# A change to a kernel

A Trainium2 kernel in Tile for eight cores. Each change is traced through the code before it is run; then its result is given, and at the end why.

## The reference

~~~python
import numpy as np
import jax
import jax.numpy as jnp
def _softmax(x, axis=-1):
    return jax.nn.softmax(x, axis=axis)
def _gelu(x):
    return jax.nn.gelu(x, approximate=True)
def _silu(x):
    return jax.nn.silu(x)
def _sigmoid(x):
    return jax.nn.sigmoid(x)
def _layernorm(x, axis=-1, eps=1e-05):
    m = jnp.mean(x, axis=axis, keepdims=True)
    v = jnp.var(x, axis=axis, keepdims=True)
    return (x - m) / jnp.sqrt(v + eps)
def _scatter_add(tgt, idx, src, axis=0):
    return tgt.at[idx].add(src)
def _segment_sum(src, seg, n):
    return jax.ops.segment_sum(src, seg, n)
kernel_name = 'mk_prb_d1_jaxref_r4_0bb327'
def setup_float32(seed: int=0):
    np.random.seed(seed)
    _w = jnp.asarray
    def _L0_attn_setup():
        import jax, jax.numpy as jnp
        import numpy as np
        H = 16
        SEG = 512
        DIL = 8
        BLOCK_M = 64
        key = jax.random.key(0)
        k1, k2, k3 = jax.random.split(key, 3)
        B, M, D = (2, 2048, 256)
        x = jax.random.normal(k1, (B, M, D), dtype=jnp.float32)
        Wqkv = jax.random.normal(k2, (3 * D, D), dtype=jnp.float32) * 0.02
        Wout = jax.random.normal(k3, (D, D), dtype=jnp.float32) * 0.02
        return {'x': x, 'Wqkv': Wqkv, 'Wout': Wout}
    _L0_attn_in = _L0_attn_setup()
    def _L0_ffn_setup():
        import jax, jax.numpy as jnp
        import numpy as np
        HIDDEN = 256
        INTER = 1024
        key = jax.random.key(0)
        k1, k2, k3, k4, k5 = jax.random.split(key, 5)
        hidden_states = jax.random.normal(k1, (4, 512, HIDDEN), dtype=jnp.float32)
        W1 = jax.random.normal(k2, (HIDDEN, INTER), dtype=jnp.float32) * (1.0 / np.sqrt(HIDDEN))
        b1 = jax.random.normal(k3, (INTER,), dtype=jnp.float32) * 0.02
        W2 = jax.random.normal(k4, (INTER, HIDDEN), dtype=jnp.float32) * (1.0 / np.sqrt(INTER))
        b2 = jax.random.normal(k5, (HIDDEN,), dtype=jnp.float32) * 0.02
        return {'hidden_states': hidden_states, 'W1': W1, 'b1': b1, 'W2': W2, 'b2': b2}
    _L0_ffn_in = _L0_ffn_setup()
    _d = {'L0_attn_x': _L0_attn_in['x'], 'L0_attn_Wqkv': _L0_attn_in['Wqkv'], 'L0_attn_Wout': _L0_attn_in['Wout'], 'L0_ffn_W1': _L0_ffn_in['W1'], 'L0_ffn_b1': _L0_ffn_in['b1'], 'L0_ffn_W2': _L0_ffn_in['W2'], 'L0_ffn_b2': _L0_ffn_in['b2']}
    _x0 = _d['L0_attn_x']
    _d['L0_attn_x'] = jax.random.normal(jax.random.fold_in(jax.random.key(0), 1), (16, 1024, 256), dtype=_x0.dtype)
    del _x0
    return _d
def reference_float32(L0_attn_x, L0_attn_Wqkv, L0_attn_Wout, L0_ffn_W1, L0_ffn_b1, L0_ffn_W2, L0_ffn_b2):
    def _L0_attn_ref(x, Wqkv, Wout):
        import jax, jax.numpy as jnp
        import numpy as np
        H = 16
        SEG = 512
        DIL = 8
        BLOCK_M = 64
        B, M, D = x.shape
        hd = D // H
        scale = hd ** (-0.5)
        S = M // SEG
        Kn = SEG // DIL
        nb = SEG // BLOCK_M
        qkv = jnp.einsum('bmd,ed->bme', x, Wqkv).reshape(B, M, 3, H, hd)
        qkv = jnp.transpose(qkv, (2, 0, 3, 1, 4))
        q, k, v = (qkv[0] * scale, qkv[1], qkv[2])
        q4 = q.reshape(B, H, S, SEG, hd)
        k4 = k.reshape(B, H, S, SEG, hd)[:, :, :, ::DIL]
        v4 = v.reshape(B, H, S, SEG, hd)[:, :, :, ::DIL]
        scores = jnp.einsum('bhspd,bhskd->bhspk', q4, k4)
        scores = scores.reshape(B, H, S, nb, BLOCK_M, Kn)
        c = jnp.max(scores, axis=4, keepdims=True)
        w = jnp.exp(scores - c)
        den = jnp.sum(w, axis=-1) + 1e-10
        num = jnp.einsum('bhsnmk,bhskd->bhsnmd', w, v4)
        out = num / den[..., None]
        out = out.reshape(B, H, M, hd)
        out = jnp.transpose(out, (0, 2, 1, 3)).reshape(B, M, D)
        return jnp.einsum('bmd,ed->bme', out, Wout)
    def _L0_ffn_ref(hidden_states, W1, b1, W2, b2):
        import jax, jax.numpy as jnp
        import numpy as np
        HIDDEN = 256
        INTER = 1024
        h = jax.nn.relu(jnp.einsum('bsh,hi->bsi', hidden_states, W1) + b1)
        return jnp.einsum('bsi,ih->bsh', h, W2) + b2
    x = L0_attn_x
    xn = _layernorm(x, axis=-1)
    x = x + _L0_attn_ref(xn, L0_attn_Wqkv, L0_attn_Wout) + _L0_ffn_ref(xn, L0_ffn_W1, L0_ffn_b1, L0_ffn_W2, L0_ffn_b2)
    return x
_drawn_inputs = setup_float32
def setup_float32(seed=0):
    import zlib
    import numpy as np
    out = dict(_drawn_inputs(seed))
    spreads = {}
    factors = {'L0_attn_Wqkv': 5.357, 'L0_attn_Wout': 5.332, 'L0_ffn_b1': 4.93, 'L0_ffn_b2': 3.541}
    for name, (base, spread) in spreads.items():
        noise = np.random.default_rng([zlib.crc32(name.encode()), seed]).standard_normal(out[name].shape)
        drawn = base * np.exp(spread * noise) if base else spread * noise
        out[name] = jnp.asarray(drawn.astype(out[name].dtype))
    for name, factor in factors.items():
        out[name] = (out[name] * factor).astype(out[name].dtype)
    return out
def setup_inputs():
    return {k: jnp.asarray(v).astype(jnp.bfloat16) for k, v in setup_float32(0).items()}
def reference(**inputs):
    out = reference_float32(**{k: v.astype(jnp.float32) for k, v in inputs.items()})
    return jax.tree.map(lambda v: v.astype(jnp.bfloat16), out)
~~~

## The kernel

This version passes the check below.

~~~python
import numpy as np
import ml_dtypes
import concourse.bass as bass
import concourse.tile as tile
from concourse import mybir
from concourse.libnrt import ArmIdentity, get_dma_mask_from_physical
BF = mybir.dt.bfloat16
F32 = mybir.dt.float32
ACT = mybir.ActivationFunctionType
ALU = mybir.AluOpType
AX = mybir.AxisListType
NSEG = 4
NJ = 4
D = 256
INTER = 1024
PA = {ArmIdentity(k, n=128).logical: ArmIdentity(k, n=128).pa for k in range(128)}
ORDER = """
vbd:G warm:A bn_0_0:D bn_0_2:D rs_0_0:A xn_0_0:G wqt_1:P xn_0_1:D rs_0_2:A wqt_0:P xn_0_2:D
wqe_1:A xn_0_3:D bn_1_0:D xt_0:P wqe_0:A b1t:P xte_0:A bn_2_0:D b1e:A rs_1_0:A kk_0:P qq_0_0:P
kke_0:A xn_1_3:G f1_0_0:P qqe_0_0:A f1_0_3:P f1e_0_0:A xn_1_0:D f1_0_2:P xn_1_2:D xn_1_1:G
bn_3_0:D rs_2_0:A f1_0_7:P f1e_0_3:A sc_0_0_1:P f1e_0_2:A xn_2_3:G sc_0_0_0:P xt_1:P f1e_0_7:A
mx_0_0_0:D qq_0_1:P xte_1:A rd_2_1:G f1_0_5:P xn_2_0:G f1_0_6:P xn_2_1:D f1e_0_5:A mx_0_0_1:D
qq_1_1:P qqe_0_1:A f1_1_2:P xn_2_2:G f1e_0_6:A sb_0_0_0:D f1_1_7:P qqe_1_1:A f1_1_6:P f1e_1_2:A
rs_3_0:G sb_0_0_1:D xt_2:P f1e_1_6:A sc_0_1_1:P xte_2:A rd_1_0:G vv_1:P mx_0_1_1:D sc_0_1_0:P
rd_0_2:G vve_1:A kk_1:P f1_2_0:P f1e_1_7:A xn_3_1:G mx_0_1_0:D f1_1_1:P kke_1:A f1e_2_0:A kk_2:P
qq_1_0:P f1e_1_1:A sb_0_1_1:D rd_0_0:G f1_2_2:P qqe_1_0:A rd_2_0:G f1_2_1:P f1e_2_2:A sb_0_1_0:D
kb_1:G f1_0_1:P f1e_2_1:A qq_2_1:P xn_3_3:G ex_0_0_1:A f1e_0_1:D sc_1_0_0:P sc_1_0_1:P qqe_2_1:D
qq_2_0:P xn_3_2:G kke_2:A ex_0_0_0:A f1_1_0:P mx_1_0_1:D f1_0_4:P qqe_2_0:A rd_3_2:G f1_1_3:P
mx_1_0_0:D f1e_1_0:A xn_3_0:G f1_1_4:P f1e_0_4:A f1_2_5:P sb_1_0_1:D f1e_1_3:A kb_2:G f1_1_5:P
f1e_2_5:A xt_3:P rd_2_3:G sb_1_0_0:D f1e_1_5:A sc_1_1_0:P rd_1_3:G xte_3:A vv_0:P rd_1_2:G
vv_2:P mx_1_1_0:D sc_1_1_1:P vve_0:A rd_0_3:G ad_0_0:P vve_2:A an_0_0:P f1e_1_4:A rd_3_3:G
mx_1_1_1:D qq_3_0:P ln_0_0:A rd_3_0:G f1_3_5:P re_0_0:A sb_1_1_0:D rd_0_1:G f2_0_0:P ex_0_1_0:A
rd_1_1:G sb_1_1_1:D f2_0_1:P rd_3_1:G qqe_3_0:A ex_0_1_1:A rd_2_2:G kk_3:P nm_0_0:D sc_2_1_0:P
kke_3:A sc_2_1_1:P f1e_3_5:A mx_2_1_0:D ad_0_1:P kb_3:G an_0_1:P ln_0_1:A f2_0_2:P mx_2_1_1:D
re_0_1:A ex_1_1_1:A wot:P f2_0_3:P nm_0_1:D woe:A sb_2_1_1:D ex_1_1_0:A qq_3_1:P op_0_3:P
op_0_2:P sb_2_1_0:D qqe_3_1:A op_0_0:P op_0_1:P ex_1_0_0:A vv_3:P fi_0_1:D ad_1_1:P vve_3:A
sc_2_0_0:P fi_0_0:D ex_1_0_1:A sc_2_0_1:P f1_3_4:P mx_2_0_1:D f2_1_2:P ln_1_1:A f1e_3_4:A
mx_2_0_0:D f1_2_7:P ex_2_1_1:A f1_2_3:P sb_2_0_1:D f2_1_3:P f1e_2_3:A f1e_2_7:A sb_2_0_0:D
ad_1_0:P re_1_1:A an_1_1:P an_1_0:P ln_1_0:A sc_3_1_0:P nm_1_1:D re_1_0:A sc_3_1_1:P f1_2_6:P
mx_3_1_0:D ex_2_1_0:A f2_1_0:P ex_2_0_0:A nm_1_0:D f2_1_1:P mx_3_1_1:D f1e_2_6:A op_1_2:P
ex_2_0_1:A f1_3_3:P sb_3_1_0:D op_1_1:P op_1_3:P f1e_3_3:A f1_2_4:P fi_1_1:D op_1_0:P f1e_2_4:A
sb_3_1_1:D ad_2_1:P ad_2_0:P ln_2_1:A an_2_0:P sc_3_0_0:P ln_2_0:A fi_1_0:D sc_3_0_1:P an_2_1:P
re_2_0:A mx_3_0_1:D f2_2_0:P re_2_1:A ex_3_1_0:A nm_2_1:D f1_3_2:P f2_2_1:P nm_2_0:D ex_3_1_1:A
mx_3_0_0:D op_2_0:P f1e_3_2:A op_2_1:P f1_3_0:P fi_2_0:D f2_2_2:P f1e_3_0:A sb_3_0_1:D op_2_2:P
f2_2_3:P sb_3_0_0:D ex_3_0_1:A f1_3_6:P ex_3_0_0:A op_2_3:P f1_3_7:P fi_2_1:D f1e_3_6:A ad_3_0:P
f1e_3_7:D ad_3_1:P ln_3_0:A f1_3_1:P re_3_0:A an_3_1:P f1e_3_1:D ln_3_1:A an_3_0:P nm_3_0:D
re_3_1:A f2_3_2:P nm_3_1:D op_3_2:P f2_3_0:P fi_3_2:D op_3_0:P f2_3_1:P fi_3_0:D op_3_1:P
f2_3_3:P fi_3_1:D op_3_3:P fi_3_3:D
"""
PE_SUB = []
WARM = 8
def input_shard_spec():
    return {"L0_attn_x": (("core_a", "core_b", "hbm"), None, None)}
def kernel(tc, ins, outs):
    nc = tc.nc
    x, Wqkv, Wout = ins["L0_attn_x"], ins["L0_attn_Wqkv"], ins["L0_attn_Wout"]
    W1, b1, W2, b2 = ins["L0_ffn_W1"], ins["L0_ffn_b1"], ins["L0_ffn_W2"], ins["L0_ffn_b2"]
    out = outs[0]
    xv = x.rearrange("b t d -> (b t) d").rearrange("(s j p) d -> s p j d", s=NSEG, j=NJ, p=128)
    ov = out.rearrange("b t d -> (b t) d").rearrange(
        "(r s j p) d -> s j p r d", r=8, s=NSEG, j=NJ, p=128)
    ident_d = nc.inline_tensor(np.eye(128, dtype=ml_dtypes.bfloat16), name="ident_c")
    p = np.arange(128)
    mask_np = np.stack([((p // 16) % 2 == 0), ((p // 16) % 2 == 1)], axis=1).astype(np.float32)
    mask_d = nc.inline_tensor(mask_np, name="mask_c")
    with (
        tc.sbuf_pool(name="const", bufs=1) as cp,
        tc.sbuf_pool(name="persist", bufs=1) as pp,
        tc.sbuf_pool(name="work", bufs=2) as wp,
        tc.psum_pool(name="ps_sc", bufs=2) as ps_sc,
        tc.psum_pool(name="ps_p", bufs=4) as ps_p,
    ):
        xs = [pp.tile([128, NJ, D], BF, name=f"x{s}") for s in range(NSEG)]
        ident = cp.tile([128, 128], BF, name="ident")
        mask = cp.tile([128, 2], F32, name="mask")
        wqkv_raw = cp.tile([128, 6, D], BF, name="wqkv_raw")
        wout_raw = cp.tile([128, 2, D], BF, name="wout_raw")
        w1 = cp.tile([128, 2, INTER], BF, name="w1")
        w2 = cp.tile([128, 8, D], BF, name="w2")
        b1r = cp.tile([8, 128], BF, name="b1r")
        b2b = cp.tile([128, D], BF, name="b2b")
        wqkv_v = Wqkv.rearrange("(c p) d -> p c d", p=128)
        nc.sync.dma_start(out=xs[0][:, 0:2], in_=xv[0][:, 0:2])
        nc.scalar.dma_start(out=xs[0][:, 2:4], in_=xv[0][:, 2:4])
        nc.sync.dma_start(out=wqkv_raw[:], in_=wqkv_v)
        nc.scalar.dma_start(out=ident[:], in_=ident_d[:, :])
        nc.sync.dma_start(out=xs[1][:], in_=xv[1])
        nc.sync.dma_start(out=b1r[:], in_=b1.rearrange("(c p) -> c p", p=128))
        nc.sync.dma_start(out=mask[:], in_=mask_d[:, :])
        nc.sync.dma_start(out=w1[:], in_=W1.rearrange("(c p) i -> p c i", p=128))
        nc.sync.dma_start(out=xs[2][:], in_=xv[2])
        nc.sync.dma_start(out=xs[3][:], in_=xv[3])
        nc.sync.dma_start(out=wout_raw[:], in_=Wout.rearrange("(c p) d -> p c d", p=128))
        nc.sync.dma_start(out=w2[:], in_=W2.rearrange("(c p) d -> p c d", p=128))
        nc.sync.dma_start(out=b2b[:], in_=b2[:].partition_broadcast(128))
        vbd = pp.tile([128, NSEG, 8, 32], BF, name="vbd")
        wqkvT = cp.tile([128, 2, 3 * D], BF, name="wqkvT")
        woutT = cp.tile([128, 2, D], BF, name="woutT")
        b1T = cp.tile([128, 8], F32, name="b1T")
        rx = pp.tile([128, NSEG, 7, NJ, D], BF, name="rx")
        def per_seg(pool, shape, dt, name):
            return [pool.tile(shape, dt, name=f"{name}{s}") for s in range(NSEG)]
        sts = per_seg(pp, [128, NJ, 6], F32, "st")
        mvs = per_seg(pp, [128, NJ, 2], F32, "mv")
        lnvs = per_seg(pp, [128, NJ], F32, "lnv")
        rstds = per_seg(pp, [128, NJ], F32, "rstd")
        xns = per_seg(pp, [128, NJ, D], BF, "xn")
        xnTs = per_seg(pp, [128, 2, 512], BF, "xnT")
        qTs = per_seg(pp, [128, 2, 512], BF, "qT")
        kbds = per_seg(pp, [128, 2, 2, 64], BF, "kbd")
        xbs = per_seg(pp, [128, NJ, D], F32, "xb")
        hTs = per_seg(pp, [128, 8, 512], BF, "hT")
        atTs = qTs
        ofs = xns
        live = {}
        czs = [pp.tile([128, 4, 32], BF, name=f"cz{k}") for k in range(2)] if PE_SUB else []
        wz = xns[NSEG - 1][:].rearrange("p a b -> p (a b)")[:, 0:512]
        mhalf = cp.tile([128, NJ], F32, name="mhalf")
        eps_ln = cp.tile([128, 1], F32, name="eps_ln")
        eps_den = cp.tile([128, 1], F32, name="eps_den")
        onesbd = cp.tile([128, 32], BF, name="onesbd")
        ws = per_seg(pp, [128, 8, 512], BF, "w")
        sds = [pp.tile([128, 1024], BF, name=f"sd{k}") for k in range(4 if PE_SUB else 5)]
        sds.append(wqkv_raw[:].rearrange("p a b -> p (a b)")[:, 0:1024])
        n_sd = iter(range(1000))
        def wtile(s):
            return ws[s]
        E = mybir.EngineType
        by_letter = {"P": nc.tensor, "A": nc.scalar, "D": nc.vector, "G": nc.gpsimd}
        def bank(shape, dt):
            return ps_p.tile(shape, dt, name="p", tag="p")
        def copy(eng, dst, src):
            (nc.scalar.copy if eng is nc.scalar else nc.vector.tensor_copy)(dst, src)
        def xk(s, dc):
            return xnTs[s][:, dc].rearrange("p (k e) -> p k e", e=8)[:, :, 0]
        def u_warm(eng):
            nc.scalar.preload_act_table_set("natural_log_exp_and_others")
        def u_vbd(eng):
            nc.gpsimd.memset(vbd[:], 0.0)
            nc.gpsimd.memset(onesbd[:], 0.0)
            nc.gpsimd.memset(onesbd[0:64, 0:16], 1.0)
            nc.gpsimd.memset(onesbd[64:128, 16:32], 1.0)
            if PE_SUB:
                for cz in czs:
                    nc.gpsimd.memset(cz[:], 0.0)
        def u_wqt(eng, dc):
            pt = live["wq", dc] = bank([128, 768], BF)
            for ec in range(6):
                nc.tensor.transpose(pt[:, ec * 128:(ec + 1) * 128],
                                    wqkv_raw[:, ec, dc * 128:(dc + 1) * 128], ident[:])
        def u_wqe(eng, dc):
            copy(eng, wqkvT[:, dc, :], live["wq", dc][:])
        def u_b1t(eng):
            live["b1"] = bank([128, 8], BF)
            nc.tensor.transpose(live["b1"][:], b1r[:], ident[0:8, 0:8])
        def u_b1e(eng):
            copy(eng, b1T[:], live["b1"][:])
        def u_wot(eng):
            pt = live["wo"] = bank([128, 2, D], BF)
            for dc in range(2):
                for ec in range(2):
                    nc.tensor.transpose(pt[:, dc, ec * 128:(ec + 1) * 128],
                                        wout_raw[:, ec, dc * 128:(dc + 1) * 128], ident[:])
        def u_woe(eng):
            copy(eng, woutT[:], live["wo"][:])
        def u_bn(eng, s, a):
            b = a + 2 if s == 0 else NJ
            for j in range(a, b):
                nc.vector.bn_stats(sts[s][:, j, :], xs[s][:, j, :])
            for j in range(a, b):
                nc.vector.bn_aggr(mvs[s][:, j, :], sts[s][:, j, :])
        def u_rs(eng, s, a):
            b = a + 2 if s == 0 else NJ
            if eng is nc.scalar:
                nc.scalar.activation(lnvs[s][:, a:b], mvs[s][:, a:b, 1], ACT.Ln, bias=eps_ln[:])
                nc.scalar.activation(rstds[s][:, a:b], lnvs[s][:, a:b], ACT.Exp, scale=-0.5)
            else:
                nc.gpsimd.tensor_scalar(lnvs[s][:, a:b], mvs[s][:, a:b, 1], 1e-5, None, ALU.add)
                nc.gpsimd.tensor_tensor(rstds[s][:, a:b], lnvs[s][:, a:b], mhalf[:, a:b], ALU.pow)
        def u_xn(eng, s, j):
            eng.tensor_scalar(xns[s][:, j, :], xs[s][:, j, :], mvs[s][:, j, 0:1],
                              rstds[s][:, j:j + 1], ALU.subtract, ALU.mult)
        def u_rd(eng, s, j):
            nc.gpsimd.tensor_tensor(xbs[s][:, j, :], xs[s][:, j, :], b2b[:], ALU.add)
        def u_xt(eng, s):
            pt = live["xt", s] = bank([128, 2, 512], BF)
            for j in range(NJ):
                for dc in range(2):
                    nc.tensor.transpose(pt[:, dc, j * 128:(j + 1) * 128],
                                        xns[s][:, j, dc * 128:(dc + 1) * 128], ident[:])
        def u_xte(eng, s):
            copy(eng, xnTs[s][:], live["xt", s][:])
        def u_kk(eng, s):
            pk = live["kk", s] = bank([128, 2, 64], F32)
            for c in range(2):
                for dc in range(2):
                    nc.tensor.matmul(pk[:, c, :], wqkvT[:, dc, D + c * 128:D + (c + 1) * 128],
                                     xk(s, dc), start=(dc == 0), stop=(dc == 1))
        def u_kke(eng, s):
            pk = live["kk", s]
            if s > 0:
                kr = live["kr", s] = wp.tile([128, 2, 64], BF, name="kr")
                copy(eng, kr[:], pk[:])
                return
            for h2 in range(2):
                if eng is nc.scalar:
                    eng.activation(kbds[s][:, :, h2, :], pk[:], ACT.Copy, scale=mask[:, h2:h2 + 1])
                else:
                    eng.tensor_scalar(kbds[s][:, :, h2, :], pk[:], mask[:, h2:h2 + 1], None, ALU.mult)
        def u_kb(eng, s):
            nc.gpsimd.tensor_tensor(kbds[s][:], live["kr", s][:].unsqueeze(2).broadcast_to([128, 2, 2, 64]),
                                    mask[:].unsqueeze(1).unsqueeze(3).broadcast_to([128, 2, 2, 64]), ALU.mult)
        def u_qq(eng, s, c):
            pq = live["qq", s, c] = bank([128, 512], F32)
            for dc in range(2):
                nc.tensor.matmul(pq[:], wqkvT[:, dc, c * 128:(c + 1) * 128], xnTs[s][:, dc, :],
                                 start=(dc == 0), stop=(dc == 1))
        def u_qqe(eng, s, c):
            copy(eng, qTs[s][:, c, :], live["qq", s, c][:])
        def u_vv(eng, s):
            pv = live["vv", s] = bank([128, 8, 32], F32)
            for dc in range(2):
                for h2 in range(2):
                    nc.tensor.matmul(pv[64 * h2:64 * h2 + 64].rearrange("p a b -> p (a b)"), xk(s, dc),
                                     wqkvT[:, dc, 2 * D:3 * D], start=(dc == 0), stop=(dc == 1))
        def u_vve(eng, s):
            pv = live["vv", s]
            copy(eng, vbd[0:64, s, :, 0:16], pv[0:64, :, 0:16])
            copy(eng, vbd[64:128, s, :, 16:32], pv[64:128, :, 16:32])
        def blocks(sc):
            return sc[:].rearrange("p h (n m) -> p (h n) m", m=64)
        def u_sc(eng, s, c, h):
            sc = live["sc", s, c, h] = ps_sc.tile([128, 2, 512], F32, name="sc")
            for k in range(2):
                rows = slice(64 * h + 32 * k, 64 * h + 32 * k + 32)
                nc.tensor.matmul(sc[:, k, :], kbds[s][rows, c].rearrange("p a b -> p (a b)"),
                                 qTs[s][rows, c, :], start=True, stop=(s, c, h) not in PE_SUB)
        def u_mx(eng, s, c, h):
            if (s, c, h) in PE_SUB:
                cm = live["mx", s, c, h] = czs[PE_SUB.index((s, c, h)) % 2]
                dst = cm[:, 2 * h:2 * h + 2, 0:8]
                src = live["sc", s, c, h][:].rearrange("p h (n m) -> p h n m", m=64)
            else:
                cm = live["mx", s, c, h] = wp.tile([128, 16], F32, name="cm", bufs=4)
                dst, src = cm[:], blocks(live["sc", s, c, h])
            nc.vector.tensor_reduce(dst, src, AX.X, ALU.max)
        def u_ct(eng, s, c, h):
            pt = live["ct", s, c, h] = bank([128, 128], BF)
            nc.tensor.transpose(pt[:], live["mx", s, c, h][:].rearrange("p a b -> p (a b)"), ident[:])
        def u_cte(eng, s, c, h):
            cT = live["cT", s, c, h] = wp.tile([128, 128], BF, name="cT", bufs=2)
            rows = slice(64 * h, 64 * h + 64)
            copy(eng, cT[rows, :], live["ct", s, c, h][rows, :])
        def u_cs(eng, s, c, h):
            for k in range(2):
                rows = slice(64 * h + 32 * k, 64 * h + 32 * k + 32)
                nc.tensor.matmul(live["sc", s, c, h][:, k, :], live["cT", s, c, h][rows, :], ind[rows, :],
                                 start=False, stop=True)
        def u_sb(eng, s, c, h):
            sd = live["sb", s, c, h] = sds[next(n_sd) % len(sds)]
            nc.vector.tensor_tensor(sd[:, 0:1024].rearrange("p (n m) -> p n m", m=64), blocks(live["sc", s, c, h]),
                                    live["mx", s, c, h][:].unsqueeze(2).broadcast_to([128, 16, 64]),
                                    ALU.subtract)
        def u_ex(eng, s, c, h):
            g = c * 4 + 2 * h
            src = (live["sc", s, c, h][:].rearrange("p k m -> p (k m)") if (s, c, h) in PE_SUB
                   else live["sb", s, c, h][:, 0:1024])
            nc.scalar.activation(wtile(s)[:, g:g + 2, :].rearrange("p a b -> p (a b)"), src, ACT.Exp, scale=0.25)
        def u_an(eng, s, c):
            pn = live["an", s, c] = bank([128, 512], F32)
            for k in range(4):
                nc.tensor.matmul(pn[32 * k:32 * k + 32, :], vbd[:, s, 4 * c + k, :], wtile(s)[:, 4 * c + k, :],
                                 start=True, stop=True)
        def u_ad(eng, s, c):
            pd = live["ad", s, c] = bank([128, 512], F32)
            for k in range(4):
                nc.tensor.matmul(pd[32 * k:32 * k + 32, :], onesbd[:], wtile(s)[:, 4 * c + k, :],
                                 start=True, stop=True)
        def u_ln(eng, s, c):
            rec = live["re", s, c] = wp.tile([128, 512], F32, name="rec", bufs=3)
            nc.scalar.activation(rec[:], live["ad", s, c][:], ACT.Ln, bias=eps_den[:])
        def u_re(eng, s, c):
            rec = live["re", s, c]
            nc.scalar.activation(rec[:], rec[:], ACT.Exp, scale=-1.0)
        def u_nm(eng, s, c):
            nc.vector.tensor_tensor(atTs[s][:, c, :], live["an", s, c][:], live["re", s, c][:], ALU.mult)
        def u_f1(eng, s, i):
            ph = live["f1", s, i] = bank([128, 512], F32)
            for dc in range(2):
                nc.tensor.matmul(ph[:], w1[:, dc, i * 128:(i + 1) * 128], xnTs[s][:, dc, :],
                                 start=(dc == 0), stop=(dc == 1))
        def u_f1e(eng, s, i):
            ph = live["f1", s, i]
            if eng is nc.scalar:
                eng.activation(hTs[s][:, i, :], ph[:], ACT.Relu, bias=b1T[:, i:i + 1])
            else:
                eng.tensor_scalar(hTs[s][:, i, :], ph[:], b1T[:, i:i + 1], 0.0, ALU.add, ALU.max)
        def po(s, j):
            if s == NSEG - 1:
                return live["po", s, j // 2][:, j % 2, 0:D]
            return live["po", s, j // 2][:, j % 2, :]
        def u_f2(eng, s, j):
            if j % 2 == 0:
                live["po", s, j // 2] = (ps_sc.tile([128, 2, 512], F32, name="sc") if s == NSEG - 1
                                         else bank([128, 2, D], F32))
            for i in range(8):
                nc.tensor.matmul(po(s, j), hTs[s][:, i, j * 128:(j + 1) * 128], w2[:, i, :],
                                 start=(i == 0 and (s == NSEG - 1 or j % 2 == 0)), stop=False)
        def u_op(eng, s, j):
            last = s == NSEG - 1 or live.setdefault(("op", s, j // 2), j) != j
            for dc in range(2):
                nc.tensor.matmul(po(s, j), atTs[s][:, dc, j * 128:(j + 1) * 128], woutT[:, dc, :],
                                 start=False, stop=(dc == 1 and last))
        def u_fi(eng, s, j):
            if s == NSEG - 1:
                nc.vector.tensor_tensor(ofs[s][:, j, :], po(s, j), xbs[s][:, j, :], ALU.add)
            else:
                js = slice(j * 2, j * 2 + 2)
                nc.vector.tensor_tensor(ofs[s][:, js, :], live["po", s, j][:], xbs[s][:, js, :], ALU.add)
        units = {k[2:]: f for k, f in list(locals().items()) if k.startswith("u_")}
        done = []
        with tc.manual_schedule(engines={E.PE, E.Activation, E.DVE, E.Pool}):
            nc.vector.memset(wz, 0.0)
            nc.gpsimd.memset(mhalf[:], -0.5)
            nc.gpsimd.memset(eps_ln[:], 1e-5)
            nc.gpsimd.memset(eps_den[:], 1e-10)
            pz = ps_sc.tile([128, 2, 512], F32, name="sc")
            def keep_warm(n):
                for k in range(n):
                    nc.tensor.matmul(pz[:, k % 2, :], wz[:, 0:128], wz, start=True, stop=True)
            keep_warm(WARM)
            for unit in ORDER.split():
                name, letter = unit.split(":")
                kind, *idx = name.split("_")
                units[kind](by_letter[letter], *map(int, idx))
                if name == "xt_0":
                    keep_warm(3)
                if kind == "fi":
                    done.append(tuple(map(int, idx)))
        pieces = [(s, j, j + 1) if s == NSEG - 1 else (s, 2 * j, 2 * j + 2) for s, j in done]
        with tc.collective(replica_groups=[list(range(8))], shared_outs=[rx[:]], sems=len(pieces)) as cc:
            for arm in tc.SwitchCoreId([mybir.EngineType.Pool, mybir.EngineType.SP], n=128):
                r = arm.logical % 8
                base = arm.logical - r
                me = PA[arm.logical]
                if r == 0:
                    total = 0
                    for q in range(1, 8):
                        total += bin(get_dma_mask_from_physical(PA[base + q].phys, me.phys)).count("1")
                    cc.wait_entry_barrier(synchronizes=[rx[:]])
                    for k, (s, a, b) in enumerate(pieces):
                        for j in range(a, b):
                            nc.sync.dma_start(out=ov[s, j][:, 0], in_=ofs[s][:, j])
                        cc.wait_inc(cc.sems[k], total, acquire=[rx[:, s, :, a:b]])
                        for j in range(a, b):
                            nc.sync.dma_start(out=ov[s, j][:, 1:8], in_=rx[:, s, :, j])
                else:
                    dst = PA[base]
                    for k, (s, a, b) in enumerate(pieces):
                        cc.remote_dma(rx[:, s, r - 1, a:b], ofs[s][:, a:b], remote_sem=cc.sems[k],
                                      pid=dst.pnc, routing_id=dst.rid,
                                      dma_engine_mask=get_dma_mask_from_physical(me.phys, dst.phys))
~~~

## The check

Each version is built for the chip and then run in the instruction-level simulator with its race detector on. The run must end, and the outputs must be finite and agree with the reference within bounds. A version can fail by a data race, a semaphore race, a deadlock, NaN or inf, wrong values, a read of memory that it has not written, or a refusal by the build. The simulator fills memory that was never written with NaN and refuses most reads of bytes that still belong to an earlier tile. Tile gives a tile its slot at its first write; tiles of one tag take their slots in the order in which the code first writes them, while other ready work may be reordered; a deadlock over slots is found when the kernel is built. The race detector takes semaphore waits and drains, with what follows from them, as order. Queue order serves between TensorE's matmuls and transposes, except in the row-tile case below; on another engine it does not order a compute instruction's write after an earlier compute instruction's read, whatever the distance. It also counts as data races, when nothing orders them, two engines on one PSUM bank and 32-partition quadrant, reads included; two matmuls from different row tiles of one tiling mode into one bank and quadrant; and two Pool instructions in which different Q7 cores both read or both write the same 16 partitions, the cores being counted from each operand's start partition. A wait on an engine's compute instruction covers its earlier compute instructions. Most reads of SBUF or PSUM bytes last written under another tensor's name are refused, padding included.

## Change 1, to the kernel above

~~~diff
--- before.py
+++ after.py
@@ -15,40 +15,44 @@
 INTER = 1024
 PA = {ArmIdentity(k, n=128).logical: ArmIdentity(k, n=128).pa for k in range(128)}
 ORDER = """
-vbd:G warm:A bn_0_0:D bn_0_2:D rs_0_0:A xn_0_0:G wqt_1:P xn_0_1:D rs_0_2:A wqt_0:P xn_0_2:D
-wqe_1:A xn_0_3:D bn_1_0:D xt_0:P wqe_0:A b1t:P xte_0:A bn_2_0:D b1e:A rs_1_0:A kk_0:P qq_0_0:P
-kke_0:A xn_1_3:G f1_0_0:P qqe_0_0:A f1_0_3:P f1e_0_0:A xn_1_0:D f1_0_2:P xn_1_2:D xn_1_1:G
-bn_3_0:D rs_2_0:A f1_0_7:P f1e_0_3:A sc_0_0_1:P f1e_0_2:A xn_2_3:G sc_0_0_0:P xt_1:P f1e_0_7:A
-mx_0_0_0:D qq_0_1:P xte_1:A rd_2_1:G f1_0_5:P xn_2_0:G f1_0_6:P xn_2_1:D f1e_0_5:A mx_0_0_1:D
-qq_1_1:P qqe_0_1:A f1_1_2:P xn_2_2:G f1e_0_6:A sb_0_0_0:D f1_1_7:P qqe_1_1:A f1_1_6:P f1e_1_2:A
-rs_3_0:G sb_0_0_1:D xt_2:P f1e_1_6:A sc_0_1_1:P xte_2:A rd_1_0:G vv_1:P mx_0_1_1:D sc_0_1_0:P
-rd_0_2:G vve_1:A kk_1:P f1_2_0:P f1e_1_7:A xn_3_1:G mx_0_1_0:D f1_1_1:P kke_1:A f1e_2_0:A kk_2:P
-qq_1_0:P f1e_1_1:A sb_0_1_1:D rd_0_0:G f1_2_2:P qqe_1_0:A rd_2_0:G f1_2_1:P f1e_2_2:A sb_0_1_0:D
-kb_1:G f1_0_1:P f1e_2_1:A qq_2_1:P xn_3_3:G ex_0_0_1:A f1e_0_1:D sc_1_0_0:P sc_1_0_1:P qqe_2_1:D
-qq_2_0:P xn_3_2:G kke_2:A ex_0_0_0:A f1_1_0:P mx_1_0_1:D f1_0_4:P qqe_2_0:A rd_3_2:G f1_1_3:P
-mx_1_0_0:D f1e_1_0:A xn_3_0:G f1_1_4:P f1e_0_4:A f1_2_5:P sb_1_0_1:D f1e_1_3:A kb_2:G f1_1_5:P
-f1e_2_5:A xt_3:P rd_2_3:G sb_1_0_0:D f1e_1_5:A sc_1_1_0:P rd_1_3:G xte_3:A vv_0:P rd_1_2:G
-vv_2:P mx_1_1_0:D sc_1_1_1:P vve_0:A rd_0_3:G ad_0_0:P vve_2:A an_0_0:P f1e_1_4:A rd_3_3:G
-mx_1_1_1:D qq_3_0:P ln_0_0:A rd_3_0:G f1_3_5:P re_0_0:A sb_1_1_0:D rd_0_1:G f2_0_0:P ex_0_1_0:A
-rd_1_1:G sb_1_1_1:D f2_0_1:P rd_3_1:G qqe_3_0:A ex_0_1_1:A rd_2_2:G kk_3:P nm_0_0:D sc_2_1_0:P
-kke_3:A sc_2_1_1:P f1e_3_5:A mx_2_1_0:D ad_0_1:P kb_3:G an_0_1:P ln_0_1:A f2_0_2:P mx_2_1_1:D
-re_0_1:A ex_1_1_1:A wot:P f2_0_3:P nm_0_1:D woe:A sb_2_1_1:D ex_1_1_0:A qq_3_1:P op_0_3:P
-op_0_2:P sb_2_1_0:D qqe_3_1:A op_0_0:P op_0_1:P ex_1_0_0:A vv_3:P fi_0_1:D ad_1_1:P vve_3:A
-sc_2_0_0:P fi_0_0:D ex_1_0_1:A sc_2_0_1:P f1_3_4:P mx_2_0_1:D f2_1_2:P ln_1_1:A f1e_3_4:A
-mx_2_0_0:D f1_2_7:P ex_2_1_1:A f1_2_3:P sb_2_0_1:D f2_1_3:P f1e_2_3:A f1e_2_7:A sb_2_0_0:D
-ad_1_0:P re_1_1:A an_1_1:P an_1_0:P ln_1_0:A sc_3_1_0:P nm_1_1:D re_1_0:A sc_3_1_1:P f1_2_6:P
-mx_3_1_0:D ex_2_1_0:A f2_1_0:P ex_2_0_0:A nm_1_0:D f2_1_1:P mx_3_1_1:D f1e_2_6:A op_1_2:P
-ex_2_0_1:A f1_3_3:P sb_3_1_0:D op_1_1:P op_1_3:P f1e_3_3:A f1_2_4:P fi_1_1:D op_1_0:P f1e_2_4:A
-sb_3_1_1:D ad_2_1:P ad_2_0:P ln_2_1:A an_2_0:P sc_3_0_0:P ln_2_0:A fi_1_0:D sc_3_0_1:P an_2_1:P
-re_2_0:A mx_3_0_1:D f2_2_0:P re_2_1:A ex_3_1_0:A nm_2_1:D f1_3_2:P f2_2_1:P nm_2_0:D ex_3_1_1:A
-mx_3_0_0:D op_2_0:P f1e_3_2:A op_2_1:P f1_3_0:P fi_2_0:D f2_2_2:P f1e_3_0:A sb_3_0_1:D op_2_2:P
-f2_2_3:P sb_3_0_0:D ex_3_0_1:A f1_3_6:P ex_3_0_0:A op_2_3:P f1_3_7:P fi_2_1:D f1e_3_6:A ad_3_0:P
-f1e_3_7:D ad_3_1:P ln_3_0:A f1_3_1:P re_3_0:A an_3_1:P f1e_3_1:D ln_3_1:A an_3_0:P nm_3_0:D
-re_3_1:A f2_3_2:P nm_3_1:D op_3_2:P f2_3_0:P fi_3_2:D op_3_0:P f2_3_1:P fi_3_0:D op_3_1:P
-f2_3_3:P fi_3_1:D op_3_3:P fi_3_3:D
+vbd:G warm:A bn_0_0:D bn_0_2:D rs_0_0:A xn_0_0:G wqt_1:P xn_0_1:D rs_0_2:A wqt_0:P xn_0_3:D
+wqe_1:A xn_0_2:D bn_1_0:D xt_0:P wqe_0:A b1t:P xte_0:A b1e:D bn_2_0:D rs_1_0:A kk_0:P f1_0_7:P
+kke_0:A xn_1_1:G qq_0_1:P f1e_0_7:A qq_0_0:P xn_1_3:D qqe_0_1:A vv_0:P rs_2_0:G xn_1_2:D
+xn_1_0:D qqe_0_0:A f1_0_3:P bn_3_0:D vve_0:A xt_1:P f1e_0_3:A xn_2_2:G sc_0_1_1:P xte_1:A
+sc_0_0_0:P f1_0_0:P mx_0_0_0:D f1_0_4:P rd_2_1:G f1e_0_0:A f1_0_1:P xn_2_0:G f1e_0_4:A
+mx_0_1_1:D qq_1_0:P f1e_0_1:A f1_1_7:P xn_2_3:G qqe_1_0:A sb_0_0_0:D f1_0_2:P f1e_1_7:A kk_1:P
+f1_0_5:P f1e_0_2:A xn_2_1:G kke_1:D qq_1_1:P sb_0_1_1:D f1e_0_5:A sc_0_0_1:P qqe_1_1:A rd_2_0:G
+vv_1:P mx_0_0_1:D ex_0_0_0:A sc_0_1_0:P rd_3_0:G xt_2:P rs_3_0:G vve_1:A mx_0_1_0:D f1_0_6:P
+xte_2:A f1_1_4:P f1_1_0:P sb_0_0_1:D kb_1:G f1e_0_6:A f1_1_3:P xn_3_2:G f1e_1_4:A f1_1_5:P
+sb_0_1_0:D f1e_1_0:A qq_2_0:P f1e_1_5:A xn_3_1:G sc_1_1_0:P f1e_1_3:D ex_0_0_1:A sc_1_1_1:P
+wot:P mx_1_1_1:D f1_2_7:P xn_3_0:G qqe_2_0:A f1_1_6:P woe:A qq_2_1:P mx_1_1_0:D xn_3_3:G
+f1e_2_7:A f1_1_1:P f1e_1_6:A f1_2_1:P sb_1_1_1:D f1e_1_1:A rd_1_2:G xt_3:P qqe_2_1:A rd_1_3:G
+ad_0_0:P sb_1_1_0:D xte_3:A sc_1_0_1:P rd_0_3:G f1_1_2:P rd_3_2:G f1e_2_1:A mx_1_0_1:D
+sc_1_0_0:P rd_2_3:G f1e_1_2:A f1_2_0:P ln_0_0:A rd_3_3:G mx_1_0_0:D f2_0_0_0:P f1e_2_0:A
+rd_0_0:G kk_2:P qq_3_0:P kke_2:A sb_1_0_1:D rd_0_1:G ex_0_1_0:A f1_2_3:P qq_3_1:P kb_2:G
+f1e_2_3:A f2_0_1_0:P sb_1_0_0:D rd_0_2:G ex_0_1_1:A f2_0_1_1:P rd_1_0:G qqe_3_0:D sc_2_1_0:P
+rd_2_2:G qqe_3_1:A sc_2_0_1:P ad_0_1:P mx_2_1_0:D re_0_0:A an_0_1:P rd_1_1:G an_0_0:P ln_0_1:A
+rd_3_1:G f2_0_0_1:P nm_0_0:D ex_1_1_0:A f2_0_2_0:P mx_2_0_1:D f1_2_4:P re_0_1:A f2_0_3_0:P
+f1e_2_4:A nm_0_1:D f2_0_2_1:P ex_1_1_1:A sb_2_1_0:D f1_3_5:P op_0_2:P ex_1_0_0:A kk_3:P op_0_0:P
+sb_2_0_1:D op_0_1:P f2_0_3_1:P kke_3:A f1e_3_5:A op_0_3:P kb_3:G fi_0_0:D vv_2:P ex_1_0_1:A
+vv_3:P fi_0_1:D sc_2_0_0:P sc_2_1_1:P vve_3:A ad_1_1:P mx_2_0_0:D vve_2:A ad_1_0:P ln_1_1:A
+an_1_0:P an_1_1:P re_1_1:A mx_2_1_1:D f2_1_0_0:P ln_1_0:A f2_1_1_0:P re_1_0:A nm_1_1:D
+f2_1_0_1:P ex_2_0_1:A f1_3_2:P sb_2_0_0:D f2_1_1_1:P f1e_3_2:A f2_1_2_0:P sb_2_1_1:D ex_2_1_0:A
+f2_1_2_1:P sc_3_1_0:P ex_2_0_0:A nm_1_0:D sc_3_1_1:P f1_2_2:P mx_3_1_1:D f2_1_3_0:P f1e_2_2:A
+f1_2_6:P ex_2_1_1:A sb_3_1_1:D op_1_1:P f1_2_5:P f1e_2_6:A op_1_0:P op_1_2:P mx_3_1_0:D
+f1e_2_5:A op_1_3:P f1_3_1:P ex_3_1_1:A f2_1_3_1:P fi_1_0:D f2_2_2_0:P f1e_3_1:A sb_3_1_0:D
+ad_2_1:P ad_2_0:P ln_2_1:A fi_1_1:D sc_3_0_0:P sc_3_0_1:P ln_2_0:A an_2_1:P mx_3_0_0:D an_2_0:P
+re_2_0:A f2_2_0_0:P re_2_1:A nm_2_0:D f2_2_0_1:P ex_3_1_0:A f2_2_1_0:P nm_2_1:D f2_2_1_1:P
+sb_3_0_0:D op_2_0:P op_2_1:P ad_3_1:P fi_2_0:D f2_2_3_0:P ln_3_1:A mx_3_0_1:D op_2_2:P re_3_1:A
+f2_2_2_1:P ex_3_0_0:A f1_3_3:P sb_3_0_1:D f2_2_3_1:P f1e_3_3:A op_2_3:P f1_3_4:P fi_2_1:D
+ex_3_0_1:A f1_3_0:P f1e_3_4:D an_3_1:P f1e_3_0:A ad_3_0:P nm_3_1:D f1_3_6:P ln_3_0:A f1_3_7:P
+re_3_0:A f1e_3_6:D an_3_0:P f1e_3_7:A f2_3_2_0:P nm_3_0:D f2_3_2_1:P op_3_2:P f2_3_3_0:P
+fi_3_2:D op_3_3:P f2_3_3_1:P f2_3_0_0:P fi_3_3:D f2_3_0_1:P op_3_0:P f2_3_1_0:P fi_3_0:D
+f2_3_1_1:P op_3_1:P fi_3_1:D
 """
 PE_SUB = []
 WARM = 8
+PO_POOLS = "ss"
 def input_shard_spec():
     return {"L0_attn_x": (("core_a", "core_b", "hbm"), None, None)}
 def kernel(tc, ins, outs):
@@ -295,22 +299,29 @@
                 eng.activation(hTs[s][:, i, :], ph[:], ACT.Relu, bias=b1T[:, i:i + 1])
             else:
                 eng.tensor_scalar(hTs[s][:, i, :], ph[:], b1T[:, i:i + 1], 0.0, ALU.add, ALU.max)
+        def in_sc(s, j):
+            return s == NSEG - 1 and PO_POOLS[j // 2] == "s"
         def po(s, j):
-            if s == NSEG - 1:
-                return live["po", s, j // 2][:, j % 2, 0:D]
-            return live["po", s, j // 2][:, j % 2, :]
-        def u_f2(eng, s, j):
-            if j % 2 == 0:
-                live["po", s, j // 2] = (ps_sc.tile([128, 2, 512], F32, name="sc") if s == NSEG - 1
+            t = live["po", s, j // 2]
+            return t[:, j % 2, 0:D]
+        def group(s, j, n_mm):
+            key = ("grp", s, j if in_sc(s, j) else j // 2)
+            left = live.get(key, 3 if in_sc(s, j) else 6)
+            first = left == (3 if in_sc(s, j) else 6)
+            live[key] = left - 1
+            return [(first and k == 0, left == 1 and k == n_mm - 1) for k in range(n_mm)]
+        def u_f2(eng, s, j, half):
+            if half == 0 and j % 2 == 0:
+                live["po", s, j // 2] = (ps_sc.tile([128, 2, 512], F32, name="sc") if in_sc(s, j)
                                          else bank([128, 2, D], F32))
-            for i in range(8):
+            for k, (start, stop) in enumerate(group(s, j, 4)):
+                i = 4 * half + k
                 nc.tensor.matmul(po(s, j), hTs[s][:, i, j * 128:(j + 1) * 128], w2[:, i, :],
-                                 start=(i == 0 and (s == NSEG - 1 or j % 2 == 0)), stop=False)
+                                 start=start, stop=stop)
         def u_op(eng, s, j):
-            last = s == NSEG - 1 or live.setdefault(("op", s, j // 2), j) != j
-            for dc in range(2):
+            for dc, (start, stop) in enumerate(group(s, j, 2)):
                 nc.tensor.matmul(po(s, j), atTs[s][:, dc, j * 128:(j + 1) * 128], woutT[:, dc, :],
-                                 start=False, stop=(dc == 1 and last))
+                                 start=start, stop=stop)
         def u_fi(eng, s, j):
             if s == NSEG - 1:
                 nc.vector.tensor_tensor(ofs[s][:, j, :], po(s, j), xbs[s][:, j, :], ALU.add)
~~~

### Trace

1. Hunks.
 - `ORDER`: every unit is re-sequenced. `f2` names gain a half index and some engine letters change (`b1e:D`, `kke_1:D`, `rs_2_0:G`, `qqe_3_0:D`). It touches the `p` tag (4 slots), `sc` (2), `cm` (4), `rec` (3), `kr` (2) and the hand-rotated list `sds`.
 - `PO_POOLS = "ss"`: a new constant.
 - `in_sc`, `po`, `group`: output view and start/stop flags, chosen by a counter in `live`.
 - `u_f2` takes `half` and runs 4 matmuls; `u_op` takes its flags from `group`.

2. Flags. For s<3, `bank([128, 2, D], F32)` is 2·256·4 = 2048 bytes, one PSUM bank holding both j of a pair. The key is `j // 2` and the count is 6: two j, each with two f2 halves and one op. Does a second start clear the first j's bits? For s=0, pair 0, the order is `f2_0_0_0`, `f2_0_1_0`, `f2_0_1_1`, `f2_0_0_1`, `op_0_0`, `op_0_1`: counts 6,5,4,3,2,1. Start falls only on the first matmul of `f2_0_0_0`; stop falls on the last of `op_0_1`. The j=1 columns find their bits clear and overwrite on first touch, then add. That is the Trainium skill's PSUM idiom of `first_mm` on only the first matmul in a bank, with disjoint columns.

3. For s=3, `in_sc` is true for both pairs, and `[128, 2, 512]` F32 gives each j its own bank; the count is 3. `f2_3_2_0 f2_3_2_1 op_3_2` counts 3,2,1. For j=3 the order is `f2_3_3_0 op_3_3 f2_3_3_1`, with stop on the last half. `fi_3_2` reads bank 0 of that tile while j=3 writes bank 1. No shared bank arises.

4. Does any `f2` or `op` look up `live["po", ...]` before it exists? The creating units are `f2_0_0_0`, `f2_0_2_0`, `f2_1_0_0`, `f2_1_2_0`, `f2_2_2_0`, `f2_2_0_0`, `f2_3_2_0`, `f2_3_0_0`. Each stands ahead of the odd j and the op of its pair. Closed.

5. The `p` slots. First trips: `wqt_1, wqt_0, xt_0, b1t`, then `kk_0` needs `wqe_1` (earlier), `f1_0_7` needs `wqe_0`, `qq_0_1` needs `xte_0`, `qq_0_0` needs `b1e:D`; all stand earlier. Middle: `f2_0_0_0` holds a slot until `fi_0_0`. Then come `ad_0_1`, `an_0_1`, `an_0_0`, filling four with `qqe_3_0` and `qqe_3_1` already listed. `f2_0_2_0` takes the slot freed by `ln_0_1`, listed before it; `f1_2_4` takes that freed by `nm_0_0`. `f1_3_5` follows `f1e_2_4`; `kk_3` follows `nm_0_1`. No wait on a later PE unit appears in this stretch.

6. The `sc` slots. `pz` is first, then `sc_0_1_1`, `sc_0_0_0`. `sc_0_0_1` comes after `sb_0_0_0` and `sb_0_1_1`; `sc_0_1_0` follows. `sc_1_1_0` and `sc_1_1_1` follow `sb_0_0_1` and `sb_0_1_0`. `sc_1_0_1` and `sc_1_0_0` follow `sb_1_1_1` and `sb_1_1_0`. At most two are live. `cm` never exceeds two live tiles there either, below its 4.

7. `sds`. `PE_SUB = []` gives 5 tiles plus the `wqkv_raw` view, so six buffers. `sd = live["sb", s, c, h] = sds[next(n_sd) % len(sds)]` assigns them by call order, and Tile does not know them as fresh tiles. Is each buffer read by its `ex` before the `sb` six calls later? Call order in the new listing: 
 - 0 `sb_0_0_0`, 1 `sb_0_1_1`, 2 `sb_0_0_1`, 3 `sb_0_1_0`, 4 `sb_1_1_1`, 5 `sb_1_1_0`;
 - 6 `sb_1_0_1` (buffer 0), 7 `sb_1_0_0` (buffer 1), 8 `sb_2_1_0` (2), 9 `sb_2_0_1` (3), 10 `sb_2_0_0` (4), 11 `sb_2_1_1` (5);
 - 12 `sb_3_1_1` (0), 13 `sb_3_1_0` (1), 14 `sb_3_0_0` (2), 15 `sb_3_0_1` (3).

8. Call 6: buffer 0 belonged to `0_0_0`; `ex_0_0_0` stands well before, next to `mx_0_0_1`. Closed.
 Call 7: buffer 1 belonged to `0_1_1`. The listing reads `f1e_2_3:A f2_0_1_0:P sb_1_0_0:D rd_0_2:G ex_0_1_1:A`. `ex_0_1_1` comes after `sb_1_0_0`. There is no other `ex_0_1_1` in the listing, and no sb call was missed: two per (s, c) pair, eight for s=0 and s=1, with `sb_1_0_0` the eighth.

9. What the machine then does. Both instructions name the same bytes `sds[1][:, 0:1024]`. Dependencies come from the access history in written order, so `ex_0_1_1` is a reader of `sb_1_0_0`'s write and waits for it. The first contents, written by `sb_0_1_1`, are overwritten unread. `ex_0_1_1` puts exp of segment 1's c=0, h=0 scores into `ws[0][:, 6:8, :]`. The read is ordered and the tile name is the same, so neither a race nor a read under another name results.

10. Against the passing order, whose calls run 0_0_0, 0_0_1, 0_1_1, 0_1_0, 1_0_1, 1_0_0, 1_1_0, 1_1_1: call 7 is `sb_1_1_1` over buffer 1 of `0_0_1`, and `ex_0_0_1` was listed long before. The count of six therefore agrees there, and the misorder is new.

11. The remaining calls. 8 overwrites `0_0_1` (read earlier); 9 overwrites `0_1_0`, whose `ex_0_1_0` precedes `sb_1_0_0`; 10 overwrites `1_1_1`, read after `f2_0_2_1`; 11 overwrites `1_1_0`; 12 overwrites `1_0_1`; 13 overwrites `1_0_0`; 14 and 15 overwrite `2_1_0` and `2_0_1`. All of those were read before. Call 5 lands in `wqkv_raw` after both `wqt` units. Only call 7 is wrong.

12. Size of the error. `ad_0_1` and `an_0_1` consume `wtile(0)[:, 4 + k]` for k=0..3, so blocks 6 and 7 are foreign: four of 16 heads over all 512 rows of segment 0. The weights are scores of another batch's tokens; with q and k entries near 0.107·16 ≈ 1.7, the scaled scores vary by about 3, so the averages over v change strongly. `Wout` (spread about 0.107) passes that on as errors of order 0.5 or more on outputs of order a few. The values stay finite: the stored differences are at most 0 and the denominators are sums of exps.

13. Other places, briefly. `rs_2_0:G` uses `mhalf`, memset on the same pool at the start and tracked by Tile. `b1e:D` and `kke_1:D` are VectorE reads of PSUM, legal by the Trainium skill's PSUM page. `kb_1` follows `kke_1`. `pieces` keeps ten entries, and both arms use the same `done` order.

14. Weighing. No build refusal, slot cycle or race was found in the stretches traced. The overwrite of `sds[1]` by `sb_1_0_0` ahead of `ex_0_1_1` is fixed by written order on every schedule. The forecast is a run that ends, finite, with wrong attention in segment 0.

Verdict before the run: it gives wrong values (chance of passing: 3 in 100).

### Result

The version gave wrong values.

~~~text
AssertionError: relative error 2.363697e-01 > 2e-2
assert 0.2363696914167971 < 0.02
~~~

## Trying a fix

Step 8 of the trace found this fault: `sb_1_0_0` reuses `sds[1]` ahead of `ex_0_1_1`. Heads 6 and 7's foreign weights explain the relative error 0.236 against the 0.02 bound. The repair lists `sb_1_0_0` directly after `ex_0_1_1`.

~~~diff
--- before.py
+++ after.py
@@ -31,5 +31,5 @@
 sc_1_0_0:P rd_2_3:G f1e_1_2:A f1_2_0:P ln_0_0:A rd_3_3:G mx_1_0_0:D f2_0_0_0:P f1e_2_0:A
 rd_0_0:G kk_2:P qq_3_0:P kke_2:A sb_1_0_1:D rd_0_1:G ex_0_1_0:A f1_2_3:P qq_3_1:P kb_2:G
-f1e_2_3:A f2_0_1_0:P sb_1_0_0:D rd_0_2:G ex_0_1_1:A f2_0_1_1:P rd_1_0:G qqe_3_0:D sc_2_1_0:P
+f1e_2_3:A f2_0_1_0:P rd_0_2:G ex_0_1_1:A sb_1_0_0:D f2_0_1_1:P rd_1_0:G qqe_3_0:D sc_2_1_0:P
 rd_2_2:G qqe_3_1:A sc_2_0_1:P ad_0_1:P mx_2_1_0:D re_0_0:A an_0_1:P rd_1_1:G an_0_0:P ln_0_1:A
 rd_3_1:G f2_0_0_1:P nm_0_0:D ex_1_1_0:A f2_0_2_0:P mx_2_0_1:D f1_2_4:P re_0_1:A f2_0_3_0:P
~~~

`ex_0_1_1` now reads what `sb_0_1_1` wrote, and the write of `sb_1_0_0` waits for it. The order within each engine is unchanged, as are the sixteen buffer assignments. `sc_2_1_0`, which needs the scores slot that `sb_1_0_0` frees, is still listed later, so no cycle arises. The other fifteen buffer uses recount cleanly, as do the matmul groups; a hidden race is the remaining risk. Chance of passing: 93 in 100.

The patched version passed the check.

The pass bears out the buffer reuse as the only fault that the check sees; the patched version was not run on a chip. The patch cures it, and gives up only the early place of `sb_1_0_0`. The rotation `sds[next(n_sd) % len(sds)]` stays open to the next reordering and could be mended instead.

"Heads 6 and 7's": 6 and 7 are blocks of two heads each, so heads 12 to 15.

"`sc_2_1_0`, which needs the scores slot that `sb_1_0_0` frees": the slot freed by `sb_1_0_1` serves it; `sc_2_0_1` needs the other.

## Why change 1 failed

`sds` is rotated by call order, so it is correct only if each `ex` is written before the `sb` six calls later. The rule is in the code; Tile orders accesses as written and knows no fresh tile here. The old order kept it: its eighth call, `sb_1_1_1`, came after `ex_0_0_1`. A chip would compute the same wrong weights, since the dataflow itself is wrong (not run).

The trace in hindsight. The forecast was right, by the real cause. Steps 7 and 8 decided it, and the recount of all sixteen sb calls agrees. Step 1 is false in "every unit is re-sequenced": the first ten units, `vbd:G` to `wqt_0:P`, keep their places, which does not touch the cause. Step 12 is false in "scores of another batch's tokens". Each core gets 2 of the 16 batches of 1024 tokens, so segments 0 and 1 of 512 tokens lie in the same batch; the foreign scores come from another segment of it. Its sizes of "order 0.5 or more" and "order a few" were estimates that the result does not measure. The doubt about flags and pool slots is settled by the patched version, which keeps those lines and passes.

To carry over. When a reordered unit list feeds a hand-rotated buffer list, number the writers in the new order and check that each buffer's reader is listed before the writer that reuses it; tracked dependencies only order the accesses as written.
